# A change to a kernel

A Trainium2 kernel in raw Bass. Each change is traced through the code before it is run; then its result is given, and at the end why.

## The inputs

The reference program's inputs, by name, type and shape:

~~~text
x: float32 [12500, 64]
src: int32 [212500]
dst: int32 [212500]
edge_attr_32: float32 [212500, 32]
L0_gnn_Wq: float32 [64, 128]
L0_gnn_bq: float32 [128]
L0_gnn_Wk: float32 [64, 128]
L0_gnn_bk: float32 [128]
L0_gnn_Wv: float32 [64, 128]
L0_gnn_bv: float32 [128]
L0_gnn_We: float32 [32, 128]
L0_gnn_Wp: float32 [128, 64]
L0_gnn_bp: float32 [64]
L0_gnn_ln1_g: float32 [64]
L0_gnn_ln1_b: float32 [64]
L0_gnn_ln2_g: float32 [64]
L0_gnn_ln2_b: float32 [64]
L0_gnn_W1: float32 [64, 64]
L0_gnn_b1: float32 [64]
L0_gnn_W2: float32 [64, 64]
L0_gnn_b2: float32 [64]
~~~

## The kernel

This version passes the check below. Parts that the changes do not touch are left out, as marked.

~~~python
import numpy as np
import concourse.bass as bass
from concourse import mybir
from contextlib import ExitStack
F32 = mybir.dt.float32
I32 = mybir.dt.int32
ALU = mybir.AluOpType
ACT = mybir.ActivationFunctionType
X_AXIS = mybir.AxisListType.X
ENG = mybir.EngineType
N, C = 12500, 64
E, CE = 212500, 32
H = 2
Z = C + CE + 1
P = 128
NP, NT = 125, 100
T = 128
K = 32
G = 8
NG = K // G
CHUNKS = -(-E // (K * T))
TILES = CHUNKS * K
JB = TILES // P
PRE = 128
PADDED = PRE + TILES * T + T
LAST_TILES, LAST_ROWS = divmod(E - (TILES - G) * T, T)
R = H * K
NARROW, WIDE = 32, 128
BATCH = 256 // NARROW
SPAN = BATCH // 2 * NARROW
NW = N + WIDE
BIG = 1e30
EPS = 1e-5
PARTS, PT = 4, 25
OT = 4
OGROUPS = NT // OT
FULL_P = 112
def gnn_kernel(nc, x, src, dst, edge_attr, Wq, bq, Wk, bk, Wv, bv, We, Wp, bp,
               ln1_g, ln1_b, ln2_g, ln2_b, W1, b1, W2, b2, out):
    ctx = ExitStack()
    with ctx:
        ctx.enter_context(nc.allow_non_contiguous_dma(reason="weight vectors as columns, tile ends"))
        def sb(name, shape, dt=F32):
            return ctx.enter_context(nc.sbuf_tensor(name, shape, dt))
        def sem(name):
            return ctx.enter_context(nc.semaphore(name))
        table = nc.dram_tensor("table", [N, C], F32).ap()
        h_rows = nc.dram_tensor("h_rows", [N, C], F32).ap()
        dst_pad = nc.dram_tensor("dst_pad", [1, PADDED], I32).ap()
        dst_rows = nc.dram_tensor("dst_rows", [TILES, T], F32).ap()
        src_cols = nc.dram_tensor("src_cols", [P, TILES], I32).ap()
        rel_cols = nc.dram_tensor("rel_cols", [P, TILES], F32).ap()
# ... lines 53 to 81 left out
        def early(rows_, n):
            taken[0] += n
            return zT_flat[0:rows_, taken[0] - n:taken[0]]
# ... lines 85 to 106 left out
        keys = sb("keys", [1, 2, 2 * K + 2], I32)
        keys_b = sb("keys_b", [1, 2 * K + 2], I32)
# ... lines 109 to 127 left out
        banks = [ctx.enter_context(nc.psum_tensor(f"bank{i}", [P, 512], F32)) for i in range(8)]
# ... lines 129 to 133 left out
        def node_dma(eng, to, frm, signal):
            eng.dma_start(to[0:FULL_P], frm[0:FULL_P]).then_inc(signal, 16)
            eng.dma_start(to[FULL_P:NP], frm[FULL_P:NP]).then_inc(signal, 16)
# ... lines 137 to 159 left out
        SEGS = 5
# ... lines 161 to 163 left out
        with nc.Block() as block:
            @block.sync
            def _(sp):
                for p in range(PARTS):
                    node_dma(sp, xs[:, p * PT:(p + 1) * PT, :], x_v[:, p * PT:(p + 1) * PT, :], x_in[p])
                for p in range(PARTS):
                    cut = slice(p * PT, (p + 1) * PT)
                    sp.wait_ge(h_ready, p + 1)
                    node_dma(sp, h_v[:, cut, :], hs[:, cut, :], table_out)
                    sp.wait_ge(*((hn_ready, p + 1) if p < PARTS - 1 else (hn_last, 1)))
                    node_dma(sp, table_v[:, cut, :], hn[:, cut, :], table_out)
                sp.wait_ge(table_out, PARTS * 64)
            @block.scalar
            def _(act):
# ... lines 178 to 188 left out
                for w, to in ((Wq, wq), (Wk, wk), (Wv, wv), (We, we)):
                    act.dma_start(to[:, :], w).then_inc(weights_in, 16)
                for i, b in enumerate((bq, bk, bv)):
                    act.dma_start(bias[:, i, :], b.rearrange("(a n) -> a n", a=1)).then_inc(weights_in, 16)
                for i, b in enumerate((ln1_g, ln1_b, ln2_g, ln2_b, b1)):
                    act.dma_start(cols[:, i:i + 1], b.rearrange("(n a) -> n a", a=1)).then_inc(weights_in, 16)
                act.dma_start(wp[:, :, :], Wp.rearrange("(h c) o -> c h o", h=H)).then_inc(weights_in, 16)
                act.dma_start(w1[:, :], W1).then_inc(weights_in, 16)
                act.dma_start(w2[:, :], W2).then_inc(weights_in, 16)
                for i, b in enumerate((bp, b2)):
                    act.dma_start(rows[:, i, :], b.rearrange("(a n) -> a n", a=1).broadcast_to([P, C])).then_inc(weights_in, 16)
                act.wait_ge(edges_in, 96)
# ... lines 201 to 207 left out
                def ln_work(s, p):
                    cut = slice(p * PT, (p + 1) * PT)
                    act.wait_ge(ln_dve, ln_at[s, p])
                    if s == 0 and p > 0:
                        act.wait_ge(pool_ln, p)
                    if s in (0, 2):
                        nc.scalar.activation(hn[:, cut, :], xs[:, cut, :], ACT.Square).then_inc(ln_act, 1)
                    else:
                        st = stat[0:NP, 2 * (s // 2) + 1, cut]
                        nc.scalar.activation(st, st, ACT.Sqrt, bias=eps_col[0:NP, :], scale=1.0 / C).then_inc(ln_act, 1)
                done = 0
                act.wait_ge(ids_pad, 4)
                for i, (s, p) in enumerate(act_order):
                    ln_work(s, p)
                    if i % 2 == 1 and done < 8:
# ... lines 223 to 257 left out
                def final(p):
                    cut = slice(p * PT, (p + 1) * PT)
                    pool.wait_ge(inv_ok, p + 1)
                    nc.gpsimd.tensor_tensor(hn[:, cut, :], xs[:, cut, :],
                                            stat[0:NP, 5, cut].unsqueeze(2).broadcast_to([NP, PT, C]), ALU.mult)\
                      .then_inc(hn_ready, 1)
# ... lines 264 to 272 left out
            def _(pe):
                pe.wait_ge(ident_ok, 3)
                for which, lst in enumerate((src_f, dst_f)):
                    pe.wait_ge(ids_f, 2 - which)
                    for q in range(4):
# ... lines 278 to 293 left out
            def _(dve):
                chain = [0]
                def link(ins):
                    chain[0] += 1
                    ins.then_inc(dve_a, 1)
                    dve.wait_ge(dve_a, chain[0])
# ... lines 300 to 302 left out
                def centre(frm, st, cut):
                    link(nc.vector.tensor_reduce(st, frm[:, cut, :], X_AXIS, ALU.add))
                    link(nc.vector.tensor_scalar(st, st, 1.0 / C, None, ALU.mult))
                    nc.vector.tensor_tensor(xs[:, cut, :], frm[:, cut, :], st.unsqueeze(2).broadcast_to([NP, PT, C]),
                                            ALU.subtract).then_inc(ln_dve, 1)
                def segment(s, p):
                    cut = slice(p * PT, (p + 1) * PT)
                    if s == 0:
                        dve.wait_ge(x_in[p], 32)
                        if p == 0:
                            centre(xs, stat[0:NP, 0, cut], cut)
                        else:
                            link(nc.vector.tensor_reduce(stat[0:NP, 0, cut], xs[:, cut, :], X_AXIS, ALU.add))
                            nc.vector.tensor_scalar(stat[0:NP, 0, cut], stat[0:NP, 0, cut], 1.0 / C, None, ALU.mult)\
                              .then_inc(mean_ready, 1)
                            dve.wait_ge(mean_ready, p)
# ... lines 319 to 323 left out
                    elif s == 2:
# ... lines 325 to 327 left out
                        nc.vector.scalar_tensor_tensor(hs[:, cut, :], xs[:, cut, :], 0.0,
                                                       inv.unsqueeze(2).broadcast_to([NP, PT, C]),
                                                       ALU.max, ALU.mult).then_inc(h_ready, 1)
                        dve.wait_ge(h_ready, p + 1)
                        centre(hs, stat[0:NP, 2, cut], cut)
                    else:
                        dve.wait_ge(ln_act, ln_at[3, p])
                        inv = stat[0:NP, 5, cut]
                        if p < PARTS - 1:
                            nc.vector.reciprocal(inv, stat[0:NP, 3, cut]).then_inc(inv_ok, 1)
                        else:
                            link(nc.vector.reciprocal(inv, stat[0:NP, 3, cut]))
                            nc.vector.tensor_tensor(hn[:, cut, :], xs[:, cut, :], inv.unsqueeze(2).broadcast_to([NP, PT, C]),
# ... lines 341 to 344 left out
                B = TILES // 4
# ... lines 346 to 351 left out
                for q in range(4):
                    v = rel_t[:, q * B:(q + 1) * B]
                    link(nc.vector.tensor_tensor(v, v, banks[q][:, 0:B], ALU.subtract))
                nc.vector.tensor_reduce(flag[:, 0:1], rel_p, X_AXIS, ALU.max).then_inc(fl_dve, 1)
                dve.wait_ge(fl_pe, 1)
                link(nc.vector.tensor_reduce(flag_row[0:1, 0:1], banks[4][0:1, 0:P], X_AXIS, ALU.max))
                nc.vector.tensor_scalar(flag_row[0:1, 1:2], flag_row[0:1, 0:1], float(NARROW - 1), None, ALU.is_le)\
                  .then_inc(fl_dve, 1)
                dve.wait_ge(fl_dve, 2)
# ... lines 361 to 385 left out
        drop_ready = sem("drop_ready")
        dve_b = sem("dve_b")
        scan_done = sem("scan_done")
        passed = {nc.tensor: sem("pe_passed"), nc.gpsimd: sem("pool_passed")}
        def wait_apart(eng, signal, value):
            eng.wait_ge(signal, value)
            eng.sem_inc(passed[eng if eng in passed else (nc.tensor if eng.engine == ENG.PE else nc.gpsimd)], 1)
        def slot(par, g):
            return par * NG + g
        def over_chunks(eng, first, body, last):
            c = first
            if c % 2:
                body(c, 1, c // 2)
                c += 1
            pairs = (last - c) // 2
            with eng.Fori(c // 2, c // 2 + pairs) as i:
                body(i * 2, 0, i)
                body(i * 2 + 1, 1, i)
            if c + 2 * pairs < last:
                body(last - 1, (last - 1) % 2, (last - 1) // 2)
        def edge_phase(W, TB, span=None):
            BT = 256 // W
            NB = K // BT
            PB = BT // TB
            ZB = min(4, BT)
            HB = BT // ZB
            UN = H * (span or PB * W)
            def windows(eng, keys_ap, b, n=PB):
                first = 1 + 2 * b * BT
                _, v = nc.values_load_multi_w_load_instructions(
                    keys_ap[0:1, first:first + 2 * TB * (n - 1) + 1:2 * TB], engines=(eng,), min_val=0, max_val=N,
                    skip_runtime_bounds_check_because="dst is a node or the padding's node N")
                return v
            before = {b: [b - 2] for b in range(2, NB)}
            after = {NB - 1: [NB - 2, NB - 1]}
            if NB == 4:
                before, after = {2: [0], 3: [2]}, {2: [1], 3: [3]}
            def offset(v, w):
                return nc.s_assert_within(v[w] - v[0], 0, span - W,
                                          skip_runtime_bounds_check_because="every pair of tiles fits a window on this path")
            def pe_scores(pe, c, par, half, b, v):
                if not (isinstance(c, int) and c == 0 and b == 0):
                    pe.wait_ge(uw_sb, c * NB + b)
                width = span or W
                for w, first in enumerate(v):
                    for h in range(H):
                        last = nc.tensor.matmul(uw_ps[0:Z, (w * H + h) * width:(w * H + h + 1) * width], amat[:, h, :],
                                                hnT[:, bass.ds(first, width)], start=True, stop=True)
                last.then_inc(uw_ready, 1)
                if b * BT % G == 0:
                    g = b * BT // G
                    pe.wait_ge(gathered[slot(par, g)], half * (16 * G) + 16 * G)
                    extra = 16 if isinstance(c, int) and c == CHUNKS - 1 and g == NG - 1 else 0
                    pe.wait_ge(attrs_in[slot(par, g)], half * 16 + 16 + extra)
                for j in range(HB):
                    bank = (b * HB + j) % 2
                    if not (isinstance(c, int) and c == 0 and b * HB + j < 2):
                        pe.wait_ge(zt_sb, c * (NB * HB) + (b * HB + j - 1))
                    for i in range(ZB):
                        k = par * K + b * BT + j * ZB + i
                        last = nc.tensor.transpose(zt_ps[bank][0:Z, i * T:(i + 1) * T], z[:, k, :], ident[:, :])
                    last.then_inc(zt_ready, 1)
            def pe_scores_end(pe, c, par, half, b):
                cut = [uwin[:, w * H * W:(w + 1) * H * W] for w in range(PB)]
                if span:
                    v = windows(ENG.PE, keys[:, par, :], b)
                    cut = [uwin[:, 0:H * span].rearrange("z (h n) -> z h n", h=H)
                           [:, :, bass.ds(offset(v, w) if w else 0, W)]
                           for w in range(PB)]
                pe.wait_ge(uw_sb, c * NB + (b + 1))
                if not (isinstance(c, int) and c == 0 and b < 2):
                    pe.wait_ge(sc_read, c * NB + (b - 1))
                for j in range(HB):
                    pe.wait_ge(zt_sb, c * (NB * HB) + (b * HB + j + 1))
                    for i in range(ZB):
                        t = j * ZB + i
                        w = t // TB
                        last = nc.tensor.matmul(sc_ps[b % 2][:, t * H * W:(t + 1) * H * W],
                                                zT[:, b % 2, t * T:(t + 1) * T],
                                                cut[w], start=True, stop=True)
                last.then_inc(sc_ready, 1)
            def pe_sums(pe, c, par, b):
                pe.wait_ge(wmat_ready, c * NB + (b + 1))
                if not (isinstance(c, int) and c == 0 and b < 2):
                    pe.wait_ge(acc_added, c * (NB * PB) + (b - 1) * PB)
                for t in range(BT):
                    w = t // TB
                    last = nc.tensor.matmul(ag_ps[b % 2][0:Z, w * H * W:(w + 1) * H * W], z[:, par * K + b * BT + t, :],
                                            wmat[:, b % 2, t * H * W:(t + 1) * H * W],
                                            start=(t % TB == 0), stop=(t % TB == TB - 1))
                last.then_inc(tiles_summed, BT)
            def pe_alphas(pe, c):
                wait_apart(pe, alpha_ready, c * NB + NB)
                if not (isinstance(c, int) and c == 0):
                    wait_apart(pe, wexp_ready, c)
                nc.tensor.transpose(sn_ps[0:R, 0:T], alpha[:, :, :].rearrange("p h k -> p (h k)"), ident[:, :])\
                  .then_inc(alphaT_ready, 1)
            def pe_ends(pe, c):
                wait_apart(pe, top_ready, c + 1)
                ends = sn_ps[0:1, T:2 * T].rearrange("a (r two) -> a r two", two=2)
                nc.tensor.transpose(ends[:, :, 0], top[:, 0:1], ident[0:R, 0:R])
                nc.tensor.transpose(ends[:, :, 1], top[:, T - 1:T], ident[0:R, 0:R]).then_inc(ends_ready, 1)
            def pe_chunk_maxima(pe, c):
                wait_apart(pe, ends_top, c * H + H)
                rows_v = top_ends[:, :, :].rearrange("a h (k two) -> a (h k) two", two=2)
                for j in range(2):
                    last = nc.tensor.matmul(sn_ps[0:R, 2 * T + j:2 * T + j + 1], rows_v[:, :, j], ones[0:1, 0:1],
                                            start=True, stop=True)
                last.then_inc(ends_cols, 1)
                pe.wait_ge(fade_ready, c + 1)
                nc.tensor.matmul(sn_ps[0:Z, 2 * T + 2:2 * T + 4], ones[0:1, 0:Z], fade[0:1, :], start=True, stop=True)\
                  .then_inc(fade_ps, 1)
            def pe_log_weights(pe, c):
                wait_apart(pe, logw_ready, c + 1)
                nc.tensor.transpose(sn_ps[:, 2 * T + R:2 * T + 2 * R], top2[:, :], ident[0:R, 0:R]).then_inc(logwT, 1)
            def pe_step(pe, c, par, half, sums=True):
                wait_apart(pe, meta_in[par], half * 64 + 64)
                n = 1 if span else PB
                v = windows(ENG.PE, keys[:, par, :], 0, n)
                for b in range(NB):
                    pe_scores(pe, c, par, half, b, v)
                    if sums and b == 0:
                        pe_alphas(pe, c - 1)
                    if sums and b == 1:
                        pe_chunk_maxima(pe, c - 1)
                    if sums:
                        for k in before.get(b, ()):
                            pe_sums(pe, c - 1, 1 - par, k)
                    if b + 1 < NB:
                        v = windows(ENG.PE, keys[:, par, :], b + 1, n)
                    pe_scores_end(pe, c, par, half, b)
                    if sums and b == 0:
                        pe_ends(pe, c - 1)
                    if sums and b == 1:
                        pe_log_weights(pe, c - 1)
                    if sums and b != NB - 1:
                        for k in after.get(b, ()):
                            pe_sums(pe, c - 1, 1 - par, k)
                if sums:
                    for k in after[NB - 1]:
                        pe_sums(pe, c - 1, 1 - par, k)
            def tensor(pe):
                pe_step(pe, 0, 0, 0, sums=False)
                over_chunks(pe, 1, lambda c, par, half: pe_step(pe, c, par, half), CHUNKS - 1)
                pe_step(pe, CHUNKS - 1, 1, CHUNKS // 2 - 1)
                pe_alphas(pe, CHUNKS - 1)
                pe_ends(pe, CHUNKS - 1)
                pe_chunk_maxima(pe, CHUNKS - 1)
                pe_log_weights(pe, CHUNKS - 1)
                for b in range(NB):
                    pe_sums(pe, CHUNKS - 1, 1, b)
            def act_fade(act, c):
                act.wait_ge(drop_ready, c + 1)
                nc.scalar.activation(fade[:, :], drop[:, :], ACT.Exp).then_inc(fade_ready, 1)
            def act_weights(act, c):
                act.wait_ge(logwT, c + 1)
                if not (isinstance(c, int) and c == 0):
                    act.wait_ge(wmat_ready, c * NB)
                nc.scalar.activation(wexp[:, :, :].rearrange("p h k -> p (h k)"), sn_ps[:, 2 * T + R:2 * T + 2 * R],
                                     ACT.Exp).then_inc(wexp_ready, 1)
            def act_step(act, c, par, half, sums=True):
                for b in range(NB):
                    act.wait_ge(uw_ready, c * NB + (b + 1))
                    if not (isinstance(c, int) and c == 0 and b == 0):
                        act.wait_ge(sc_ready, c * NB + b)
                    nc.scalar.activation(uwin[:, 0:UN], uw_ps[0:Z, 0:UN], ACT.Copy).then_inc(uw_sb, 1)
                    for j in range(HB):
                        act.wait_ge(zt_ready, c * (NB * HB) + (b * HB + j + 1))
                        nc.scalar.activation(zT[:, b % 2, j * ZB * T:(j + 1) * ZB * T], zt_ps[(b * HB + j) % 2][0:Z, 0:ZB * T],
                                             ACT.Copy).then_inc(zt_sb, 1)
                    if sums and b == 1:
                        act_fade(act, c - 1)
                        act_weights(act, c - 1)
            def scalar(act):
                act_step(act, 0, 0, 0, sums=False)
                over_chunks(act, 1, lambda c, par, half: act_step(act, c, par, half), CHUNKS)
                act_fade(act, CHUNKS - 1)
                act_weights(act, CHUNKS - 1)
            IN_SUMS, IN_SCORES, IN_SCAN = NB, NB, 14
            per_step = IN_SUMS + IN_SCORES + IN_SCAN
            class Own:
                def __init__(self, dve, start):
                    self.dve, self.start, self.n = dve, start, 0
                def link(self, ins):
                    self.n += 1
                    ins.then_inc(dve_b, 1)
                    self.dve.wait_ge(dve_b, self.start + self.n)
            def dve_pick(own, offsets, b):
                own.link(nc.vector.tensor_tensor(
                    pick[:, :].rearrange("p (t w) -> p t w", w=W),
                    iota[:, 0:W].unsqueeze(1).broadcast_to([P, BT, W]),
                    offsets[:, b * BT:(b + 1) * BT].unsqueeze(2).broadcast_to([P, BT, W]), ALU.is_equal))
            def picked():
                return pick[:, :].rearrange("p (t w) -> p t w", w=W).unsqueeze(2).broadcast_to([P, BT, H, W])
            def four(ap):
                return ap.rearrange("p (t h w) -> p t h w", h=H, w=W)
            def dve_weights(dve, own, c, b):
                dve_pick(own, rel_b[:, :], b)
                if b == 0:
                    dve.wait_ge(wexp_ready, c + 1)
                if not (isinstance(c, int) and c == 0 and b < 2):
                    dve.wait_ge(tiles_summed, c * K + (b - 1) * BT)
                w = wexp[:, :, b * BT:(b + 1) * BT].rearrange("p h t -> p t h").unsqueeze(3).broadcast_to([P, BT, H, W])
                nc.vector.tensor_tensor(four(wmat[:, b % 2, :]), picked(), w, ALU.mult).then_inc(wmat_ready, 1)
                dve.wait_ge(wmat_ready, c * NB + (b + 1))
            def dve_add(dve, c, b, v):
                dve.wait_ge(tiles_summed, c * K + (b + 1) * BT)
                for w in range(PB):
                    if not (isinstance(c, int) and c == 0 and b + w == 0):
                        dve.wait_ge(acc_added, c * (NB * PB) + (b * PB + w))
                    a = acc[0:Z, :, bass.ds(v[w], W)]
                    nc.vector.tensor_tensor(a, a, ag_ps[b % 2][0:Z, w * H * W:(w + 1) * H * W]
                                            .rearrange("p (h w) -> p h w", h=H), ALU.add).then_inc(acc_added, 1)
            def dve_scores(dve, own, c, par, half, b):
                if b == 0:
                    dve.wait_ge(meta_in[par], half * 64 + 64)
                dve_pick(own, rel[:, par, :], b)
                dve.wait_ge(sc_ready, c * NB + (b + 1))
                if not (isinstance(c, int) and c == 0 and b == 0):
                    dve.wait_ge(alpha_ready, c * NB + b)
                nc.vector.tensor_tensor(four(prod[:, :]), four(sc_ps[b % 2][:, :]), picked(), ALU.mult).then_inc(sc_read, 1)
                dve.wait_ge(sc_read, c * NB + (b + 1))
                if b == 0 and not (isinstance(c, int) and c == 0):
                    dve.wait_ge(alphaT_ready, c)
                nc.vector.tensor_reduce(alpha[:, :, b * BT:(b + 1) * BT].rearrange("p h t -> p t h"),
                                        four(prod[:, :]), X_AXIS, ALU.add).then_inc(alpha_ready, 1)
            def dve_tile_maxima(dve, own, c, par):
                d = drow[:, par, :]
                kk = keys[:, par, :]
                own.link(nc.vector.tensor_tensor(keep[:, 1:T], d[:, 1:T], d[:, 0:T - 1], ALU.is_equal))
                own.link(nc.vector.tensor_scalar(keep[:, 1:T], keep[:, 1:T], 2 * BIG, -BIG, ALU.mult, ALU.add))
                own.link(nc.vector.tensor_tensor(keep2[:, 0:2 * K], kk[:, 1:2 * K + 1], kk[:, 0:2 * K], ALU.is_equal))
                own.link(nc.vector.tensor_scalar(keep2[:, 0:2 * K], keep2[:, 0:2 * K], 2 * BIG, -BIG, ALU.mult, ALU.add))
                dve.wait_ge(alphaT_ready, c + 1)
                own.link(nc.vector.tensor_tensor_scan(far[:, :], keep[:, 0:T], sn_ps[0:R, 0:T], -BIG, ALU.min, ALU.max))
                nc.vector.tensor_tensor_scan(top[:, T - 1::-1], keep[:, T:0:-1], far[:, T - 1::-1], -BIG, ALU.min, ALU.max)\
                  .then_inc(top_ready, 1)
            def dve_chunk_maxima(dve, own, c, par):
                dve.wait_ge(ends_ready, c + 1)
                for h in range(H):
                    ins = nc.vector.tensor_tensor_scan(fwd2[:, h, :], keep2[:, 0:2 * K], sn_ps[0:1, T + h * 2 * K:T + (h + 1) * 2 * K],
                                                       carry[:, h:h + 1], ALU.min, ALU.max)
                    own.link(ins)
                for h in range(H):
                    nc.vector.tensor_tensor_scan(top_ends[:, h, ::-1], keep2[:, 2 * K:0:-1], fwd2[:, h, ::-1], -BIG,
                                                 ALU.min, ALU.max).then_inc(ends_top, 1)
                dve.wait_ge(ends_top, c * H + H)
                own.link(nc.vector.scalar_tensor_tensor(gone[:, :], top_ends[:, :, 0], keep2[0:1, 0:1], carry[:, :], ALU.min, ALU.max))
                nc.vector.tensor_tensor(drop[:, :], carry[:, :], gone[:, :], ALU.subtract).then_inc(drop_ready, 1)
                dve.wait_ge(drop_ready, c + 1)
                own.link(nc.vector.tensor_copy(carry[:, :], top_ends[:, :, 2 * K - 1]))
            def dve_log_weights(dve, own, c, par):
                d = drow[:, par, :]
                kk = keys[:, par, :]
                nc.vector.memset(spare[:, :], 0.0)
                _, open_node = nc.values_load_multi_w_load_instructions(
                    kk[0:1, 0:1], engines=(ENG.DVE,), min_val=0, max_val=N,
                    skip_runtime_bounds_check_because="dst is a node or the padding's node N")
                own.link(nc.vector.tensor_scalar(far[:, :], d, d[:, 0:1], -BIG, ALU.not_equal, ALU.mult))
                dve.wait_ge(ends_cols, c + 1)
                dve.wait_ge(fade_ps, c + 1)
                own.link(nc.vector.scalar_tensor_tensor(top2[:, :], far[:, :], sn_ps[0:R, 2 * T:2 * T + 1], top[:, :], ALU.add, ALU.max))
                own.link(nc.vector.tensor_scalar(far[:, :], d, d[:, T - 1:T], -BIG, ALU.not_equal, ALU.mult))
                own.link(nc.vector.scalar_tensor_tensor(top[:, :], far[:, :], sn_ps[0:R, 2 * T + 1:2 * T + 2], top2[:, :], ALU.add, ALU.max))
                if isinstance(c, int) and c == 0:
                    dve.wait_ge(acc_zero, 1)
                else:
                    dve.wait_ge(acc_added, c * (NB * PB))
                node = acc[0:Z, :, bass.ds(open_node[0], 1)]
                own.link(nc.vector.tensor_tensor(node, node, sn_ps[0:Z, 2 * T + 2:2 * T + 4].unsqueeze(2), ALU.mult))
                nc.vector.tensor_tensor(top2[:, :], sn_ps[0:R, 0:T], top[:, :], ALU.subtract).then_inc(logw_ready, 1)
                nc.vector.tensor_copy(rel_b[:, :], rel[:, par, :])
                nc.vector.tensor_copy(keys_b[:, :], kk).then_inc(scan_done, 1)
                dve.wait_ge(scan_done, c + 1)
            def dve_summed(dve, own, c, k, behind=lambda: None):
                dve.wait_ge(scan_done, c + 1)
                nc.vector.memset(spare[:, :], 0.0)
                v = windows(ENG.DVE, keys_b[:, :], k)
                behind()
                dve_add(dve, c, k, v)
                if k + 2 < NB:
                    dve_weights(dve, own, c, k + 2)
            def dve_step(dve, c, par, half, sums=True):
                own = Own(dve, (c - 1) * per_step + IN_SCORES if sums else 0)
                if sums:
                    dve_tile_maxima(dve, own, c - 1, 1 - par)
                for b in range(NB):
                    if sums:
                        for k in before.get(b, ()):
                            dve_summed(dve, own, c - 1, k)
                    dve_scores_b = lambda b=b: dve_scores(dve, own, c, par, half, b)
                    later = after.get(b, ()) if sums else ()
                    if not later:
                        dve_scores_b()
                    for j, k in enumerate(later):
                        dve_summed(dve, own, c - 1, k, dve_scores_b if j == 0 else lambda: None)
                    if sums and b == 0:
                        dve_chunk_maxima(dve, own, c - 1, 1 - par)
                        dve_log_weights(dve, own, c - 1, 1 - par)
                    if sums and b == 1:
                        dve_weights(dve, own, c - 1, 0)
                        dve_weights(dve, own, c - 1, 1)
                assert own.n == (per_step if sums else IN_SCORES), own.n
            def vector(dve):
                dve_step(dve, 0, 0, 0, sums=False)
                over_chunks(dve, 1, lambda c, par, half: dve_step(dve, c, par, half), CHUNKS)
                own = Own(dve, (CHUNKS - 1) * per_step + IN_SCORES)
                dve_tile_maxima(dve, own, CHUNKS - 1, (CHUNKS - 1) % 2)
                dve_chunk_maxima(dve, own, CHUNKS - 1, (CHUNKS - 1) % 2)
                dve_log_weights(dve, own, CHUNKS - 1, (CHUNKS - 1) % 2)
                dve_weights(dve, own, CHUNKS - 1, 0)
                dve_weights(dve, own, CHUNKS - 1, 1)
                for b in range(NB):
                    dve_summed(dve, own, CHUNKS - 1, b)
                dve.wait_ge(acc_added, CHUNKS * NB * PB)
            return tensor, scalar, vector
        narrow_phase = edge_phase(NARROW, 2, SPAN)
        wide_phase = edge_phase(WIDE, 1)
        def either(engine, builder, which):
            _, v = nc.values_load_multi_w_load_instructions(narrow_i[0:1, 0:1], engines=(engine,), min_val=0, max_val=1,
                                                            skip_runtime_bounds_check_because="a comparison's result")
            with builder.If(v[0] > 0):
                narrow_phase[which](builder)
            with builder.Else():
                wide_phase[which](builder)
        with nc.Block() as block:
            @block.gpsimd
            def _(pool):
                def gather(c, par, half):
                    for g in range(NG):
                        if g == 0:
                            wait_apart(pool, idx_in[par], half * 16 + 16)
                        if not (isinstance(c, int) and c < 2):
                            wait_apart(pool, tiles_summed, (c - 2) * K + (g + 1) * G)
                        for k in range(g * G, (g + 1) * G):
                            pool.indirect_dma_start(z[:, par * K + k, 0:C], None, table,
                                                    bass.IndirectOffsetOnAxis(ap=idx[:, par, k:k + 1], axis=0))\
                                .then_inc(gathered[slot(par, g)], 16)
# ... lines 724 to 727 left out
            def _(sp):
                def attrs(c, par, g):
                    cols_ = z[:, par * K + g * G:par * K + (g + 1) * G, C:C + CE]
                    first = (c * NG + g) * G * T
                    sp.dma_start(cols_, edge_attr[bass.ds(first, G * T), :].rearrange("(k p) f -> p k f", p=T))\
                      .then_inc(attrs_in[slot(par, g)], 16)
                def loads(c, par, half, last=False):
                    early = isinstance(c, int) and c < 2
                    if not early:
                        for g in range(NG):
                            sp.wait_ge(gathered[slot(par, g)], half * (16 * G))
                    sp.dma_start(idx[:, par, :], src_cols[:, bass.ds(c * K, K)]).then_inc(idx_in[par], 16)
                    if not early:
                        sp.wait_ge(scan_done, c - 1)
                    sp.dma_start(rel[:, par, :], rel_cols[:, bass.ds(c * K, K)]).then_inc(meta_in[par], 16)
                    ends = dst_pad[0, bass.ds(c * (K * T) + (PRE - 1), (K + 1) * T)].rearrange("(k e) -> k e", e=T)[:, 0:2]
                    sp.dma_start(keys[:, par, :].rearrange("a (k two) -> a k two", two=2), ends.unsqueeze(0))\
                      .then_inc(meta_in[par], 16)
                    for h in range(H):
                        sp.dma_start(drow[h * K:(h + 1) * K, par, :], dst_rows[bass.ds(c * K, K), :]).then_inc(meta_in[par], 16)
                    for g in range(NG):
                        if not early:
                            sp.wait_ge(tiles_summed, (c - 2) * K + (g + 1) * G)
                        if last and g == NG - 1:
# ... lines 752 to 755 left out
                            sp.dma_start(z[0:LAST_ROWS, k0 + LAST_TILES, C:C + CE], edge_attr[e0 + LAST_TILES * T:E, :])\
                              .then_inc(attrs_in[slot(par, g)], 16)
                        else:
                            attrs(c, par, g)
                loads(0, 0, 0)
                loads(1, 1, 0)
                over_chunks(sp, 2, lambda c, par, half: loads(c, par, half), CHUNKS - 2)
                loads(CHUNKS - 2, 0, CHUNKS // 2 - 1)
                loads(CHUNKS - 1, 1, CHUNKS // 2 - 1, last=True)
            @block.tensor
            def _(pe):
# ... lines 767 to 773 left out
                uz, uh = unit[:, 0:Z], unit[:, Z:Z + C + 1]
                for i, (w, last_row) in enumerate(((wq, 0), (wk, 1), (wv, 2))):
                    n = C + 1 if i == 0 else Z
                    for h in range(H):
                        o = banks[3 + i][0:C, h * 128:h * 128 + n]
                        hc = slice(h * C, (h + 1) * C)
                        nc.tensor.matmul(o, w[:, hc], spread_q[:, :] if i == 0 else spread[:, :], start=True, stop=False)
                        if i:
                            nc.tensor.matmul(o, we[:, hc], spread_e[:, :], start=False, stop=False)
                        last = nc.tensor.matmul(o, bias[:, i, hc], uh if i == 0 else uz, start=False, stop=True)
                    last.then_inc(w_pe, 1)
                pe.wait_ge(w_act, 3)
# ... lines 786 to 795 left out
                pe.wait_ge(z_ones, 1)
                either(ENG.PE, pe, 0)
            @block.scalar
            def _(act):
                def columns(q):
                    act.wait_ge(hn_t, q + 1)
                    v = hnT[0:C, 0:N].rearrange("c (p t) -> c t p", t=NT)[:, q * OT:(q + 1) * OT, :]
                    nc.scalar.activation(v, zt_ps[q % 2][0:C, 0:OT * NP].rearrange("c (t p) -> c t p", p=NP), ACT.Copy)\
                      .then_inc(hn_c, 1)
                for q in range(NT // OT):
                    columns(q)
                for i, (w, n) in enumerate(((wqT, C + 1), (wkT, Z), (wvT, Z))):
                    act.wait_ge(w_pe, i + 1)
                    nc.scalar.activation(w[:, :, :], banks[3 + i][0:C, 0:256].rearrange("c (h n) -> c h n", h=H)[:, :, 0:n],
# ... lines 810 to 814 left out
                nc.scalar.activation(vmat[:, :, 0:C], banks[7][0:Z, 0:256].rearrange("c (h n) -> c h n", h=H)[:, :, 0:C],
                                     ACT.Copy).then_inc(w_act, 1)
                either(ENG.Activation, act, 1)
            @block.vector
            def _(dve):
                k = [0]
                def link(ins):
                    k[0] += 1
                    ins.then_inc(w_late, 1)
                    dve.wait_ge(w_late, k[0])
                nc.vector.memset(z[:, :, Z - 1:Z], 1.0).then_inc(z_ones, 1)
                link(nc.vector.memset(spread[:, :], 0.0))
                g, b = cols[:, 0:1], cols[:, 1:2]
                link(nc.vector.tensor_scalar(spread[:, 0:C], ident[0:C, 0:C], g, None, ALU.mult))
                link(nc.vector.tensor_copy(spread[:, Z - 1:Z], b))
                link(nc.vector.tensor_scalar(spread_q[:, 0:C], ident[0:C, 0:C], g, None, ALU.mult))
                link(nc.vector.tensor_copy(spread_q[:, C:C + 1], b))
                link(nc.vector.tensor_copy(spread_e[:, C:C + CE], ident[0:CE, 0:CE]))
# ... lines 833 to 840 left out
                link(nc.vector.tensor_tensor(b1c[:, :], banks[2][0:C, 0:1], cols[:, 4:5], ALU.add))
                nc.vector.tensor_scalar(w1[:, :], w1[:, :], cols[:, 2:3], None, ALU.mult).then_inc(w_dve, 1)
                dve.wait_ge(w_dve, 2)
                dve.wait_ge(hn_c, NT // OT)
                nc.vector.memset(acc[0:Z, :, :], 0.0).then_inc(acc_zero, 1)
                either(ENG.DVE, dve, 2)
        at = [0]
        def room(n, shape_to, np_=NP):
            v = zflat[0:np_, at[0]:at[0] + n]
            at[0] += n
            return v.rearrange(*shape_to[0:1], **shape_to[1])
        tc_ = ("p (t c) -> p t c", dict(c=C))
        GS = OT * C
# ... lines 854 to 870 left out
        def of(v, g, n=1):
            return v[:, bass.ds(g * OT, n * OT)]
# ... lines 873 to 882 left out
        LINKS = 6
        LAG = 3
        def there(g):
            return not isinstance(g, int) or 0 <= g < OGROUPS
        def slots(eng, slot):
            def one(g):
                b = g - LAG
                slot(g, g % 2, b, b % 2, (b - 1) // 2, g // 2 if g % 2 == 0 and g < OGROUPS else None)
            peeled = LAG + 4
            for g in range(peeled):
                one(g)
            with eng.Fori((peeled - LAG) // 2, OGROUPS // 2 - 2) as i:
                slot(i * 2 + LAG, 1, i * 2, 0, i - 1, None)
                slot(i * 2 + (LAG + 1), 0, i * 2 + 1, 1, i, i + 2)
            for g in range(OGROUPS - 2, OGROUPS + LAG + 1):
                one(g)
        with nc.Block() as block:
            @block.sync
            def _(sp):
                def load(g, s):
                    for v, to in ((h_v, hb[s]), (x_v, xb[s])):
                        node_dma(sp, to, v[:, bass.ds(g * OT, OT), :], hx_in[s])
                def store(g, s):
                    sp.wait_ge(fin_ready, g + 1)
                    node_dma(sp, out_v[:, bass.ds(g * OT, OT), :], fin[s], out_done[s])
                def following(g, s):
                    sp.wait_ge(ox_ready, g - 1)
                    load(g, s)
                BEHIND = LAG + 1
# ... lines 912 to 925 left out
            def _(act):
                def pack(g, s):
                    if not isinstance(g, int) or g > 1:
                        act.wait_ge(pr_ready, g - 1)
                    v = acc[0:Z, :, 0:N].rearrange("z h (p t) -> z h t p", t=NT)[:, :, bass.ds(g * OT, OT), :]
                    for h in range(H):
                        nc.scalar.activation(st[s][:, h], v[:, h], ACT.Copy).then_inc(st_ready, 1)
                def slot(g, s, b, z, half, e):
                    if there(b):
                        act.wait_ge(oT_ps, b + 1)
                        nc.scalar.activation(oT[z], banks[4][0:C, 0:OT * NP], ACT.Copy).then_inc(oT_sb, 1)
                    if there(g + 1):
                        pack(g + 1, 1 - s)
                    if there(g):
                        act.wait_ge(oc_ready, g + 1)
                        nc.scalar.activation(osq[s], of(oc, g), ACT.Square).then_inc(sq_ready, 1)
                    if e is not None:
                        act.wait_ge(var_ready, g + 1)
                        n = 1 if isinstance(e, int) and e == 0 else 2
                        v = of(var, g - (n - 1), n)
                        nc.scalar.activation(v, v, ACT.Sqrt, bias=eps_col[0:NP, :], scale=1.0 / C).then_inc(sd_ready, 1)
                    if there(b):
                        act.wait_ge(hid_ps, b + 1)
                        nc.scalar.activation(hT[z], banks[5][0:C, 0:OT * NP], ACT.Gelu, bias=b1c[:, :]).then_inc(hid_sb, 1)
# ... lines 950 to 953 left out
                def body(g, s, i):
                    pool.wait_ge(hx_in[s], i * 64 + 64)
                    nc.gpsimd.tensor_tensor(hb[s], hb[s], rows[0:NP, 0, :].unsqueeze(1).broadcast_to([NP, OT, C]), ALU.add)\
                      .then_inc(hbp_ready, 1)
                    nc.gpsimd.tensor_tensor(xb[s], xb[s], rows[0:NP, 1, :].unsqueeze(1).broadcast_to([NP, OT, C]), ALU.add)\
                      .then_inc(xb_ready, 1)
                    pool.wait_ge(o_ready, g + 1)
                    pool.wait_ge(xb_ready, g + 1)
                    nc.gpsimd.tensor_tensor(of(ob, g), oo[s], xb[s], ALU.add).then_inc(ox_ready, 1)
# ... lines 963 to 969 left out
            def _(pe):
                def project(g, s):
                    pe.wait_ge(st_ready, g * H + H)
                    if not (isinstance(g, int) and g < 2):
                        pe.wait_ge(pr_read, g * H - H)
                    for h in range(H):
                        for t in range(OT):
                            last = nc.tensor.matmul(banks[2 * s + h][0:NP, t * (C + 1):(t + 1) * (C + 1)], st[s][:, h, t, :], vmat[:, h, :],
                                                    start=True, stop=True)
                    last.then_inc(pr_ready, 1)
                def turn(b, s):
                    wait_apart(pe, norm_ready, b + 1)
                    if not (isinstance(b, int) and b == 0):
                        wait_apart(pe, oT_sb, b)
                    for t in range(OT):
                        last = nc.tensor.transpose(banks[4][0:C, t * NP:(t + 1) * NP], on[s][:, t, :], ident[0:NP, 0:NP])
                    last.then_inc(oT_ps, 1)
                def second(b, s):
                    pe.wait_ge(hid_sb, b + 1)
                    if not (isinstance(b, int) and b < 2):
                        pe.wait_ge(fin_ready, b - 1)
                    for t in range(OT):
                        last = nc.tensor.matmul(banks[6 + s][0:NP, t * C:(t + 1) * C], hT[s][:, t * NP:(t + 1) * NP], w2[:, :],
                                                start=True, stop=True)
                    last.then_inc(y_ps, 1)
                def first(b, s):
                    wait_apart(pe, oT_sb, b + 1)
                    if not (isinstance(b, int) and b == 0):
                        wait_apart(pe, hid_sb, b)
                    nc.tensor.matmul(banks[5][0:C, 0:OT * NP], w1[:, :], oT[s], start=True, stop=True).then_inc(hid_ps, 1)
                def slot(g, s, b, z, half, e):
                    if there(g):
                        project(g, s)
                    if there(b):
                        turn(b, z)
                    if there(b - 1):
                        second(b - 1, 1 - z)
                    if there(b):
                        first(b, z)
                slots(pe, slot)
            @block.vector
            def _(dve):
                def centre(g, s):
                    n = [0]
                    def link(ins):
                        n[0] += 1
                        ins.then_inc(dve_c, 1)
                        dve.wait_ge(dve_c, g * LINKS + n[0])
# ... lines 1018 to 1037 left out
                def variance(g, s):
                    dve.wait_ge(sq_ready, g + 1)
                    nc.vector.tensor_reduce(of(var, g), osq[s], X_AXIS, ALU.add).then_inc(var_ready, 1)
                def end_round(e, g):
                    n = 1 if isinstance(e, int) and e == 0 else 2
                    dve.wait_ge(sd_ready, e + 1)
                    nc.vector.memset(spare[:, :], 0.0)
                    v = of(var, g - (n - 1), n)
                    nc.vector.reciprocal(v, v).then_inc(inv_ready, 1)
                    dve.wait_ge(inv_ready, e + 1)
                def normalise(b, s):
                    if not (isinstance(b, int) and b < 2):
                        dve.wait_ge(oT_ps, b - 1)
                    nc.vector.tensor_tensor(on[s], of(oc, b), of(var, b).unsqueeze(2).broadcast_to([NP, OT, C]), ALU.mult)\
                      .then_inc(norm_ready, 1)
                def finish(b, s, half):
                    dve.wait_ge(y_ps, b + 1)
                    dve.wait_ge(ox_ready, b + 1)
                    if not isinstance(b, int) or b > 1:
                        dve.wait_ge(out_done[s], half * 32)
                    nc.vector.tensor_tensor(fin[s], banks[6 + s][0:NP, 0:OT * C].rearrange("p (t c) -> p t c", c=C), of(ob, b),
                                            ALU.add).then_inc(fin_ready, 1)
                def slot(g, s, b, z, half, e):
                    if there(g):
                        centre(g, s)
                    if there(b - 1):
                        finish(b - 1, 1 - z, half)
                    if there(g):
                        variance(g, s)
                    if e is not None:
                        end_round(e, g)
                    if there(b + 1):
                        normalise(b + 1, 1 - z)
                slots(dve, slot)
    return nc
_INS = ["x", "src", "dst", "edge_attr_32"] + [
    "L0_gnn_" + n for n in ("Wq", "bq", "Wk", "bk", "Wv", "bv", "We", "Wp", "bp", "ln1_g", "ln1_b", "ln2_g", "ln2_b",
                            "W1", "b1", "W2", "b2")]
def kernel(**inputs):
    import concourse.bacc as _bacc
    from concourse.bass_utils import run_bass_kernel_spmd as _run
    nc = _bacc.Bacc("TRN2", target_bir_lowering=False, num_devices=1)
    arrays, args = {}, []
    for name in _INS:
        a = np.ascontiguousarray(inputs[name])
        arrays[f"in_{name}"] = a
        args.append(nc.dram_tensor(f"in_{name}", a.shape, mybir.dt.from_np(a.dtype), kind="ExternalInput").ap())
    out = nc.dram_tensor("out_0", (N, C), F32, kind="ExternalOutput").ap()
    gnn_kernel(nc, *args, out)
    return _run(nc, [arrays], core_ids=[0]).results[0]["out_0"]
~~~

## The check

Each version is built for the chip and then run in the instruction-level simulator with its race detector on. The run must end, and the outputs must be finite and agree with the reference within bounds. A version can fail by a data race, a semaphore race, a deadlock, NaN or inf, wrong values, a read of memory that it has not written, or a refusal by the build. The simulator fills memory that was never written with NaN and refuses most reads of bytes that still belong to an earlier tile.

## Change 1, to the kernel above

~~~diff
--- before.py
+++ after.py
@@ -416,14 +416,11 @@
                     keys_ap[0:1, first:first + 2 * TB * (n - 1) + 1:2 * TB], engines=(eng,), min_val=0, max_val=N,
                     skip_runtime_bounds_check_because="dst is a node or the padding's node N")
                 return v
-            before = {b: [b - 2] for b in range(2, NB)}
-            after = {NB - 1: [NB - 2, NB - 1]}
-            if NB == 4:
-                before, after = {2: [0], 3: [2]}, {2: [1], 3: [3]}
+            summed = {b: range(max(0, 2 * (b - NB // 2)), 2 * (b - NB // 2) + 2) for b in range(NB // 2, NB)}
             def offset(v, w):
                 return nc.s_assert_within(v[w] - v[0], 0, span - W,
                                           skip_runtime_bounds_check_because="every pair of tiles fits a window on this path")
-            def pe_scores(pe, c, par, half, b, v):
+            def pe_scores(pe, c, par, half, b, v, between):
                 if not (isinstance(c, int) and c == 0 and b == 0):
                     pe.wait_ge(uw_sb, c * NB + b)
                 width = span or W
@@ -432,6 +429,7 @@
                         last = nc.tensor.matmul(uw_ps[0:Z, (w * H + h) * width:(w * H + h + 1) * width], amat[:, h, :],
                                                 hnT[:, bass.ds(first, width)], start=True, stop=True)
                 last.then_inc(uw_ready, 1)
+                between()
                 if b * BT % G == 0:
                     g = b * BT // G
                     pe.wait_ge(gathered[slot(par, g)], half * (16 * G) + 16 * G)
@@ -503,14 +501,14 @@
                 n = 1 if span else PB
                 v = windows(ENG.PE, keys[:, par, :], 0, n)
                 for b in range(NB):
-                    pe_scores(pe, c, par, half, b, v)
+                    def between(b=b):
+                        if sums and b == 1:
+                            pe_chunk_maxima(pe, c - 1)
+                        for k in summed.get(b, ()) if sums else ():
+                            pe_sums(pe, c - 1, 1 - par, k)
+                    pe_scores(pe, c, par, half, b, v, between)
                     if sums and b == 0:
                         pe_alphas(pe, c - 1)
-                    if sums and b == 1:
-                        pe_chunk_maxima(pe, c - 1)
-                    if sums:
-                        for k in before.get(b, ()):
-                            pe_sums(pe, c - 1, 1 - par, k)
                     if b + 1 < NB:
                         v = windows(ENG.PE, keys[:, par, :], b + 1, n)
                     pe_scores_end(pe, c, par, half, b)
@@ -518,12 +516,6 @@
                         pe_ends(pe, c - 1)
                     if sums and b == 1:
                         pe_log_weights(pe, c - 1)
-                    if sums and b != NB - 1:
-                        for k in after.get(b, ()):
-                            pe_sums(pe, c - 1, 1 - par, k)
-                if sums:
-                    for k in after[NB - 1]:
-                        pe_sums(pe, c - 1, 1 - par, k)
             def tensor(pe):
                 pe_step(pe, 0, 0, 0, sums=False)
                 over_chunks(pe, 1, lambda c, par, half: pe_step(pe, c, par, half), CHUNKS - 1)
@@ -657,12 +649,10 @@
                 nc.vector.tensor_copy(rel_b[:, :], rel[:, par, :])
                 nc.vector.tensor_copy(keys_b[:, :], kk).then_inc(scan_done, 1)
                 dve.wait_ge(scan_done, c + 1)
-            def dve_summed(dve, own, c, k, behind=lambda: None):
+            def dve_summed(dve, own, c, k):
                 dve.wait_ge(scan_done, c + 1)
                 nc.vector.memset(spare[:, :], 0.0)
-                v = windows(ENG.DVE, keys_b[:, :], k)
-                behind()
-                dve_add(dve, c, k, v)
+                dve_add(dve, c, k, windows(ENG.DVE, keys_b[:, :], k))
                 if k + 2 < NB:
                     dve_weights(dve, own, c, k + 2)
             def dve_step(dve, c, par, half, sums=True):
@@ -670,15 +660,9 @@
                 if sums:
                     dve_tile_maxima(dve, own, c - 1, 1 - par)
                 for b in range(NB):
-                    if sums:
-                        for k in before.get(b, ()):
-                            dve_summed(dve, own, c - 1, k)
-                    dve_scores_b = lambda b=b: dve_scores(dve, own, c, par, half, b)
-                    later = after.get(b, ()) if sums else ()
-                    if not later:
-                        dve_scores_b()
-                    for j, k in enumerate(later):
-                        dve_summed(dve, own, c - 1, k, dve_scores_b if j == 0 else lambda: None)
+                    for k in summed.get(b, ()) if sums else ():
+                        dve_summed(dve, own, c - 1, k)
+                    dve_scores(dve, own, c, par, half, b)
                     if sums and b == 0:
                         dve_chunk_maxima(dve, own, c - 1, 1 - par)
                         dve_log_weights(dve, own, c - 1, 1 - par)
~~~

### Trace

1. The diff, hunk by hunk.
 - Hunk 1: `before`/`after` are replaced by `summed`, a map from score batch b to the sum batches k. `pe_scores` takes a callable `between`.
 - Hunk 2: `between()` runs after the `uw_ps` matmuls and their `uw_ready` increment, ahead of the waits on `gathered`, `attrs_in`, `zt_sb` and the `zt_ps` transposes.
 - Hunk 3: `pe_step` puts `pe_chunk_maxima` (b = 1; `sn_ps`, `ends_top`, `ends_cols`, `fade_ready`, `fade_ps`) and `pe_sums` (`ag_ps`, `wmat_ready`, `acc_added`, `tiles_summed`) into `between`.
 - Hunk 4: the sums at the end of a step are dropped.
 - Hunk 5: `dve_summed` loses `behind`.
 - Hunk 6: `dve_step` runs the summed batches before `dve_scores`.
 - No hunk alters `act_step`, `act_fade` or `act_weights`.

2. Constants. CHUNKS = ceil(212500 / 4096) = 52. Narrow: BT = 8, NB = 4, PB = 4, ZB = 4, HB = 2. Wide: BT = 2, NB = 16, PB = 2, ZB = 2, HB = 1.

3. The map `summed`. Narrow: b = 2 gives range(0, 2), b = 3 gives range(2, 4). Wide: b = 8 gives 0, 1; b = 11 gives 6, 7; b = 15 gives 14, 15. Each k occurs once and in order, so `tiles_summed` still grows by K = 32 a chunk. b = 1 is in neither map, so at b = 1 `between` holds only `pe_chunk_maxima`.

4. Do the sums and the adds wait on each other, narrow, chunk c-1 = 0, at c = 1?
 - PE at b = 2: sums 0 and 1 wait `wmat_ready` 1 and 2, which `dve_weights(..., 0)` and `(..., 1)` supply at the end of the DVE's b = 1. Neither waits on `acc_added`, since c = 0 and b < 2.
 - DVE at b = 2: `dve_summed(0)` waits `tiles_summed` 8, adds four windows, then builds weights 2, waiting `tiles_summed` 0 + (2-1)*8 = 8. `dve_summed(1)` waits 16 and builds weights 3.
 - PE at b = 3: sum 2 waits `wmat_ready` 3 and `acc_added` 4; sum 3 waits 4 and 8. All come from the DVE's b = 2.
 - DVE at b = 3 adds batches 2 and 3 at `tiles_summed` 24 and 32, with nothing later needed from PE.
 In a middle chunk, c-1 = 20, sum 0 waits `acc_added` 20*16 - 4 = 316 and sum 1 waits 320, both from the chunk before. This cycle does not exist.

5. Wide, same question: at b = 8, sums 0 and 1, then the DVE's adds 0 and 1 and weights 2 and 3; at b = 9, sums 2 and 3 find them. At b = 15 sums 14 and 15 find weights made at b = 14. Consistent to the end.

6. Own-chain count: the links are 4 picks for the sums, 4 for the scores and 14 in the scan on the narrow path. Moving `dve_summed` before `dve_scores` changes the order but not the number, and `own.n` is counted in issue order. The assert holds. Dropping `behind` moves the load of the windows next to its use; the `scan_done` wait before it is kept.

7. The moved `pe_chunk_maxima`. Its body is: `wait_apart(pe, ends_top, c * H + H)`, two matmuls with `ends_cols`, then `pe.wait_ge(fade_ready, c + 1)`, then the matmul that increments `fade_ps`. Who meets `ends_top`? The DVE's `dve_chunk_maxima` after `dve_scores` of b = 0, which needs `ends_ready` from `pe_ends` after `pe_scores_end` of b = 0. All precede PE's b = 1, so with c-1 = 0 `ends_top` reaches 2 and PE proceeds.

8. Who meets `fade_ready` 1? The printed producer is `act_fade`: `nc.scalar.activation(fade[:, :], drop[:, :], ACT.Exp).then_inc(fade_ready, 1)`. Its place in `act_step` is `if sums and b == 1:`, after the loop over j of the same b. That loop has `act.wait_ge(zt_ready, c * (NB * HB) + (b * HB + j + 1))`. So before the first `act_fade`, ScalarE has to pass the `zt_ready` waits of c = 1, b = 1.
 Narrow: 8 + 3 = 11 for j = 0, then 12. Wide: 16 + 2 = 18.

9. What has PE given to `zt_ready` when it stands in `between` at c = 1, b = 1? Narrow: 8 from chunk 0 and 2 from c = 1, b = 0, hence 10. Wide: 16 + 1 = 17. The next increment is `last.then_inc(zt_ready, 1)` in the j loop of `pe_scores`, which now follows `between()`. In the old order `pe_scores(pe, c, par, half, b, v)` returned, its transposes issued, before `pe_chunk_maxima`.

10. Could those transposes go ahead of the wait? The wait stands in PE's own instruction stream before them. The Trainium skill's tensor engine page says only LDWEIGHTS is pulled ahead while matmuls stay in program order, and a transpose is a matmul there. The reorder window cannot lift a matmul over a wait in the program. ScalarE's queue is strict FIFO by the same page, so `act_fade` cannot overtake the zT copy that waits for `zt_ready` 11.

11. Is the ScalarE block reached? ACT at c = 1, b = 1 waits `uw_ready` c*NB + 2 = 6, met by PE before `between()`, and `sc_ready` 5, met by `pe_scores_end` of b = 0. It copies `uwin`, then stops at `zt_ready` 11. PE stops at `fade_ready` 1. Each needs the other. The DVE stops in `dve_log_weights` at `fade_ps` 1, so it gives neither semaphore. The wide path closes the same ring with 18 and 17.

12. Is an earlier escape possible? `act_fade(act, CHUNKS - 1)` lies after all steps. The left-out lines hold mostly setup and the node phases; the two semaphores belong to the edge phase's own counts. The case c = 0 runs with `sums=False`, so `between` does nothing there and chunk 0 finishes; the first failure is at c = 1, peeled by `over_chunks` as `body(1, 1, 0)`.

13. Remaining places: the earlier sums use `ag_ps` with the same `acc_added` guards, and `z` of the other half is released later by `tiles_summed`, as the loader waits on it. Nothing found there.

14. Weighing: the sum and add order of steps 4 to 6 holds. The ring of steps 8 to 11 is certain on every schedule and both paths, and no data fault precedes it in the printed lines. The forecast is a deadlock in the second chunk, with PE on `fade_ready` and ScalarE on `zt_ready`.

Verdict before the run: it deadlocks (chance of passing: 3 in 100).

### Result

The version deadlocked.

~~~text
DeadlockException: Deadlock detected!
simulate(): machine quiescent with 17 timeline(s) still parked — deadlock:
  Core 0: PE waits for ACT, ACT waits for PE.
  The program has branches, so an instruction said to be still to come may never run.
  Core 0: PE is stuck at I-1571 (Matmult, kernel.py:494): fade_ready (Sem170) is 0 and must be >= 1. ACT I-6536 (Activati
~~~

## Trying a fix

Steps 8 to 11 found this ring. The message's PE, stuck on `fade_ready` (0, must be 1), is the wait in `pe_chunk_maxima`; its ACT line is cut before naming `zt_ready`. Only that call need follow the transposes; the `pe_sums` calls can stay in `between`.

~~~diff
--- before.py
+++ after.py
@@ -503,6 +503,4 @@
                 for b in range(NB):
                     def between(b=b):
-                        if sums and b == 1:
-                            pe_chunk_maxima(pe, c - 1)
                         for k in summed.get(b, ()) if sums else ():
                             pe_sums(pe, c - 1, 1 - par, k)
@@ -510,4 +508,6 @@
                     if sums and b == 0:
                         pe_alphas(pe, c - 1)
+                    if sums and b == 1:
+                        pe_chunk_maxima(pe, c - 1)
                     if b + 1 < NB:
                         v = windows(ENG.PE, keys[:, par, :], b + 1, n)
~~~

At b = 1 the transposes now raise `zt_ready` to 12 (narrow) or 18 (wide) before PE waits on `fade_ready`, so ScalarE reaches `act_fade`. The sums in `between` need `wmat_ready` and `acc_added` from DVE work of earlier score batches, which needs none of the transposes behind them. No count changes. The remaining risk is a semaphore or data race in the reordered sums and adds, which the deadlock could have hidden; the printed guards cover them. Chance of passing: 90 in 100.

The patched version passed the check.

The run confirms that the ring is gone and that no second fault hid behind it in the simulator, on the path that ran; the patched version was not run on a chip. The patch cures the fault. It gives up one part of the change: `pe_chunk_maxima` no longer runs ahead of the transposes of b = 1. "Only that call need follow the transposes" holds while `act_fade` stays behind the zT copies; moving `act_fade` ahead of them is another place to mend.

## Why change 1 failed

The rule, from the code: in one engine's program, a wait may not stand before increments of that same engine that the wait's producer needs first. In the kernel before the change, `pe_scores` had issued the transposes of b = 1 before `pe_chunk_maxima` began, which protected these lines. A chip would hang too: the Trainium skill's tensor engine page keeps matmuls in program order, pulling only LDWEIGHTS ahead, and holds ScalarE to strict FIFO.

The trace in hindsight. The forecast was right. Steps 8 to 11 decided it and hold. The message confirms PE's wait and the ring between PE and ACT; it does not print ScalarE's semaphore or say which path ran, so `zt_ready` rests on the code. Step 12 touches left-out lines, though the printed `act_fade` calls carry the argument. It also says that chunk 0 finishes; only its scores do, since its sums belong to the step of c = 1. Step 13's "earlier sums" fits the narrow path; on the wide path sums 0 to 10 move to a later b. Neither slip touches the ring. The freedom from a cycle in the sums and adds, steps 4 and 5, is supported, for whichever path the check ran, by the patched version, which keeps `summed` and the sums in `between` and passed; for the other path it rests on the code.

To carry over. When a block containing a wait moves earlier on one engine, find where the producing engine issues that increment, and check that none of the waits in front of it is met, directly or through another engine, by instructions the block now precedes.
